# Start-up load ordering and constant semaphores, and prefetch of window start nodes on the scalar engine

A Trainium2 kernel in raw Bass, reviewed for correctness before it was run.

## The reference

~~~python
import numpy as np
import jax
import jax.numpy as jnp
def _softmax(x, axis=-1):
    return jax.nn.softmax(x, axis=axis)
def _gelu(x):
    return jax.nn.gelu(x, approximate=True)
def _silu(x):
    return jax.nn.silu(x)
def _sigmoid(x):
    return jax.nn.sigmoid(x)
def _layernorm(x, axis=-1, eps=1e-05):
    m = jnp.mean(x, axis=axis, keepdims=True)
    v = jnp.var(x, axis=axis, keepdims=True)
    return (x - m) / jnp.sqrt(v + eps)
def _scatter_add(tgt, idx, src, axis=0):
    return tgt.at[idx].add(src)
def _segment_sum(src, seg, n):
    return jax.ops.segment_sum(src, seg, n)
kernel_name = 'mk_gnn_resnorm_d2_gnn_r32_cc3522'
def setup_inputs(seed: int=0):
    np.random.seed(seed)
    _w = jnp.asarray
    def _rec_inputs():
        import jax
        import jax.numpy as jnp
        _gk = jax.random.key(seed)
        x = -0.0005121 + 1.001 * jax.random.normal(jax.random.fold_in(_gk, 1), (3125, 16), jnp.float32)
        _s = jax.random.randint(jax.random.fold_in(_gk, 2), (50000,), 0, 3125, jnp.int32)
        _d = jax.random.randint(jax.random.fold_in(_gk, 3), (50000,), 0, 3125, jnp.int32)
        _loop = jnp.arange(3125, dtype=jnp.int32)
        src = jnp.concatenate([_s, _d, _loop])
        dst = jnp.concatenate([_d, _s, _loop])
        _o = jnp.argsort(dst, stable=True)
        src = src[_o]
        dst = dst[_o]
        edge_attr_16 = -0.00010739 + 0.99994 * jax.random.normal(jax.random.fold_in(_gk, 12), (103125, 16), jnp.float32)
        edge_type_90 = jax.random.randint(jax.random.fold_in(_gk, 14), (103125,), 0, 90, jnp.int32)
        return (x, src, dst, edge_attr_16, edge_type_90)
    x, src, dst, edge_attr_16, edge_type_90 = _rec_inputs()
    def _L0_gnn_setup():
        import jax, jax.numpy as jnp
        import numpy as np
        N_NODES = 6250
        N_EDGES = 100000
        F_IN = 16
        N_CLASSES = 16
        def _gin_conv(x, src, dst, eps, wa, ba, wb, bb, n_nodes):
            agg = jax.ops.segment_sum(x[src], dst, num_segments=n_nodes)
            h = (1.0 + eps) * x + agg
            h = jax.nn.relu(h @ wa + ba) @ wb + bb
            return h
        key = jax.random.key(seed)
        ks = jax.random.split(key, 8)
        s = 1.0 / np.sqrt(F_IN)
        return {'x': jax.random.normal(ks[0], (N_NODES, F_IN), dtype=jnp.float32), 'edge_index': jax.random.randint(ks[1], (2, N_EDGES), 0, N_NODES, dtype=jnp.int32), 'eps1': jnp.zeros((), dtype=jnp.float32), 'w1a': jax.random.normal(ks[2], (F_IN, 16), dtype=jnp.float32) * s, 'b1a': jnp.zeros((16,), dtype=jnp.float32), 'w1b': jax.random.normal(ks[3], (16, 16), dtype=jnp.float32) * 0.25, 'b1b': jnp.zeros((16,), dtype=jnp.float32), 'eps2': jnp.zeros((), dtype=jnp.float32), 'w2a': jax.random.normal(ks[4], (16, N_CLASSES), dtype=jnp.float32) * 0.25, 'b2a': jnp.zeros((N_CLASSES,), dtype=jnp.float32), 'w2b': jax.random.normal(ks[5], (N_CLASSES, N_CLASSES), dtype=jnp.float32) * 0.25, 'b2b': jnp.zeros((N_CLASSES,), dtype=jnp.float32)}
    _L0_gnn_all = _L0_gnn_setup()
    _L0_gnn_in = {k: v for k, v in _L0_gnn_all.items() if k in ('eps1', 'w1a', 'b1a', 'w1b', 'b1b', 'eps2', 'w2a', 'b2a', 'w2b', 'b2b')}
    del _L0_gnn_all
    def _L1_gnn_setup():
        import jax, jax.numpy as jnp
        import numpy as np
        N, E, IN, OUT, R, B = (50000, 25000, 16, 16, 90, 30)
        key = jax.random.key(seed)
        ks = jax.random.split(key, 9)
        h = jax.random.normal(ks[0], (N, IN), dtype=jnp.float32)
        he = jax.random.normal(ks[1], (E, IN), dtype=jnp.float32)
        Ws = jax.random.normal(ks[2], (OUT, IN), dtype=jnp.float32) * 0.1
        Wa = jax.random.normal(ks[3], (1, 3 * OUT), dtype=jnp.float32) * 0.1
        weight = jax.random.normal(ks[4], (B, IN, OUT), dtype=jnp.float32) * 0.1
        w_comp = jax.random.normal(ks[5], (R, B), dtype=jnp.float32) * 0.1
        src = jax.random.randint(ks[6], (E,), 0, N)
        dst = jax.random.randint(ks[7], (E,), 0, N)
        rel_type = jax.random.randint(ks[8], (E,), 0, R)
        return {'h': h, 'he': he, 'Ws': Ws, 'Wa': Wa, 'weight': weight, 'w_comp': w_comp, 'src': src, 'dst': dst, 'rel_type': rel_type}
    _L1_gnn_all = _L1_gnn_setup()
    _L1_gnn_in = {k: v for k, v in _L1_gnn_all.items() if k in ('Ws', 'Wa', 'weight', 'w_comp')}
    del _L1_gnn_all
    return {'x': x, 'src': src, 'dst': dst, 'edge_attr_16': edge_attr_16, 'edge_type_90': edge_type_90, 'L0_gnn_eps1': _L0_gnn_in['eps1'], 'L0_gnn_w1a': _L0_gnn_in['w1a'], 'L0_gnn_b1a': _L0_gnn_in['b1a'], 'L0_gnn_w1b': _L0_gnn_in['w1b'], 'L0_gnn_b1b': _L0_gnn_in['b1b'], 'L0_gnn_eps2': _L0_gnn_in['eps2'], 'L0_gnn_w2a': _L0_gnn_in['w2a'], 'L0_gnn_b2a': _L0_gnn_in['b2a'], 'L0_gnn_w2b': _L0_gnn_in['w2b'], 'L0_gnn_b2b': _L0_gnn_in['b2b'], 'L1_gnn_Ws': _L1_gnn_in['Ws'], 'L1_gnn_Wa': _L1_gnn_in['Wa'], 'L1_gnn_weight': _L1_gnn_in['weight'], 'L1_gnn_w_comp': _L1_gnn_in['w_comp']}
def reference(x, src, dst, edge_attr_16, edge_type_90, L0_gnn_eps1, L0_gnn_w1a, L0_gnn_b1a, L0_gnn_w1b, L0_gnn_b1b, L0_gnn_eps2, L0_gnn_w2a, L0_gnn_b2a, L0_gnn_w2b, L0_gnn_b2b, L1_gnn_Ws, L1_gnn_Wa, L1_gnn_weight, L1_gnn_w_comp):
    import jax
    import jax.numpy as jnp
    def _L0_gnn_ref(x, edge_index, eps1, w1a, b1a, w1b, b1b, eps2, w2a, b2a, w2b, b2b):
        import jax, jax.numpy as jnp
        import numpy as np
        N_NODES = 6250
        N_EDGES = 100000
        F_IN = 16
        N_CLASSES = 16
        def _gin_conv(x, src, dst, eps, wa, ba, wb, bb, n_nodes):
            agg = jax.ops.segment_sum(x[src], dst, num_segments=n_nodes)
            h = (1.0 + eps) * x + agg
            h = jax.nn.relu(h @ wa + ba) @ wb + bb
            return h
        src, dst = (edge_index[0], edge_index[1])
        n = x.shape[0]
        h = jax.nn.relu(_gin_conv(x, src, dst, eps1, w1a, b1a, w1b, b1b, n))
        h = _gin_conv(h, src, dst, eps2, w2a, b2a, w2b, b2b, n)
        return jax.nn.log_softmax(h, axis=1)
    def _L1_gnn_ref(h, he, Ws, Wa, weight, w_comp, src, dst, rel_type):
        import jax, jax.numpy as jnp
        import numpy as np
        N, E, IN, OUT, R, B = (50000, 25000, 16, 16, 90, 30)
        n_nodes, in_dim = h.shape
        num_bases, _, out_dim = weight.shape
        num_rels = w_comp.shape[0]
        V = weight.reshape(in_dim, num_bases, out_dim)
        W_rel = jnp.matmul(w_comp, V).reshape(num_rels, in_dim, out_dim)
        h_src = h[src]
        z_src = h_src @ Ws.T
        z_dst = h[dst] @ Ws.T
        z_e = he @ Ws.T
        e = jnp.concatenate([z_src, z_e, z_dst], axis=1) @ Wa.T
        msg = jnp.einsum('ei,eio->eo', h_src, W_rel[rel_type]) * e
        h_out = jax.ops.segment_sum(msg, dst, num_segments=n_nodes)
        return h_out
    edge_index = jnp.stack([src, dst])
    x = _layernorm(x + _L0_gnn_ref(x, edge_index, L0_gnn_eps1, L0_gnn_w1a, L0_gnn_b1a, L0_gnn_w1b, L0_gnn_b1b, L0_gnn_eps2, L0_gnn_w2a, L0_gnn_b2a, L0_gnn_w2b, L0_gnn_b2b), axis=-1)
    x = _layernorm(x + _L1_gnn_ref(x, edge_attr_16, L1_gnn_Ws, L1_gnn_Wa, L1_gnn_weight, L1_gnn_w_comp, src, dst, edge_type_90), axis=-1)
    return x
_drawn_inputs = setup_inputs
def setup_inputs(seed=0):
    import zlib
    import numpy as np
    out = dict(_drawn_inputs(seed))
    spreads = {'L0_gnn_b1a': (0.0, 0.8),
     'L0_gnn_b1b': (0.0, 0.573),
     'L0_gnn_b2a': (0.0, 2.0),
     'L0_gnn_b2b': (0.0, 2.0)}
    factors = {}
    for name, (base, spread) in spreads.items():
        noise = np.random.default_rng([zlib.crc32(name.encode()), seed]).standard_normal(out[name].shape)
        drawn = base * np.exp(spread * noise) if base else spread * noise
        out[name] = jnp.asarray(drawn.astype(out[name].dtype))
    for name, factor in factors.items():
        out[name] = (out[name] * factor).astype(out[name].dtype)
    return out
~~~

## The kernel before

This version passed the check below.

Parts that the change does not touch are left out, as marked.

~~~python
import numpy as np
import concourse.bass as bass
import concourse.mybir as mybir
from contextlib import ExitStack
FP32 = mybir.dt.float32
BF16 = mybir.dt.bfloat16
FP16 = mybir.dt.float16
I32 = mybir.dt.int32
ALU = mybir.AluOpType
ACT = mybir.ActivationFunctionType
AX = mybir.AxisListType
P = 128
NODES, F = 3125, 16
EDGES = 103125
RELS, BASES = 90, 30
L = 8
B = 4
NODES_PAD = B * P * L
HI = -(-NODES // L)
FULL = NODES // (P * L)
LAST_P = (NODES - FULL * P * L) // L
LAST_L = NODES - FULL * P * L - LAST_P * L
TILES = -(-EDGES // P)
EDGE_BLOCKS = -(-TILES // P)
FULL_EB = TILES // P
LAST_T = EDGES // P - FULL_EB * P
LAST_E = EDGES - (FULL_EB * P + LAST_T) * P
CH = 13
CHUNKS = TILES // CH
assert CHUNKS * CH == TILES and CHUNKS % 2 == 0
PAD_DST = 8 * (HI + 100)
YW = F + 1
SLOTS = 6
KS = SLOTS * F
YCOLS = RELS * YW
YBANK = YCOLS // 3
EPS = 1e-5
NC = -(-NODES // P)
G = 2
W = 12
WINDOWS = TILES // G
CW = 13
WCHUNKS = WINDOWS // CW
assert WCHUNKS * CW * G == TILES and WCHUNKS % 2 == 1
SLOTS_W = 7
LO_GROUPS = ((0, 4), (4, 7), (7, 10), (10, 13))
LO_T = G * max(b - a for a, b in LO_GROUPS)
assert LO_GROUPS[-1][1] == CW
QW = 6
PAIRS = 3
assert QW % PAIRS == 0
FX = F + 1
QT, DT = QW * G, (CW - QW) * G
KC = 4
HC = -(-NC // KC)
DSTS = NODES + W - 1
NB = -(-NODES // 512)
ROWS_P = [P] * FULL + [LAST_P + (LAST_L > 0)]
# ... lines 59 to 72 left out
def build_gnn(nc, x, src, dst, attr, etype, eps1, w1a, b1a, w1b, b1b, eps2, w2a, b2a, w2b, b2b,
              ws, wa, weight, w_comp, ident_c, iota_hi_c, lane_l_c, slot_c, check_c, lane_c, out):
    h_tab = nc.dram_tensor("h_tab", [NODES_PAD, F], FP32, kind="Internal").ap()
    wp_tab = nc.dram_tensor("wp_tab", [3 * F * RELS, F], BF16, kind="Internal").ap()
    y_tab = nc.dram_tensor("y_tab", [sum(ROWS_P) * L * RELS, YW], FP32, kind="Internal").ap()
    x2_tab = nc.dram_tensor("x2_tab", [NODES_PAD, F], FP32, kind="Internal").ap()
    rem_tab = nc.dram_tensor("rem_tab", [EDGE_COLS * P], FP16, kind="Internal").ap()
    type_tab = nc.dram_tensor("type_tab", [EDGE_COLS * P], FP16, kind="Internal").ap()
    ctx = ExitStack()
    with ctx:
        def sb(name, shape, dt=FP32):
            return ctx.enter_context(nc.sbuf_tensor(name, shape, dt))
        def sem(name):
            return ctx.enter_context(nc.semaphore(name))
# ... lines 87 to 158 left out
        SRC, ROW, DHI, DLO = range(4)
# ... lines 160 to 202 left out
        spread_dig = carve([P, 2 * 2 * QT * P], FP16).rearrange("p (k d e) -> p k d e", k=2, d=2)
        src_oh = carve([P, 2 * KC * QT * P], BF16).rearrange("p (k c e) -> p k c e", k=2, c=KC)
        type_oh = carve([P, 2 * QT * P], BF16).rearrange("p (k e) -> p k e", k=2)
        distance = carve([P, QT * P], BF16)
        MW = 2 * F + 1
        mess = carve([P, 2 * CW * G * MW]).rearrange("p (k t w) -> p k t w", k=2, t=CW * G)
        picked = carve([P, 2 * G * HC * FX]).rearrange("p (k t h f) -> p k t h f", k=2, t=G, h=HC)
        prod = carve([P, 4 * G * F * F]).rearrange("p (t i o) -> p t i o", t=4 * G, i=F)
        x_src = carve([P, QT * FX]).rearrange("p (t f) -> p t f", t=QT)
        mscale = carve([P, CW * G])
        di_st = carve([P, 2 * DT], I32).rearrange("p (k t) -> p k t", k=2)
        lo_st = carve([P, 2 * CW * G]).rearrange("p (k t) -> p k t", k=2)
        lg_st = carve([P, 2 * CW * G]).rearrange("p (k t) -> p k t", k=2)
        gr_st = carve([P, 2 * QT]).rearrange("p (k t) -> p k t", k=2)
        PS = [ctx.enter_context(nc.psum_tensor(f"ps{k}", [P, 512], FP32)) for k in range(8)]
        s_const = sem("const_loaded")
        s_w = sem("weights_loaded")
        s_kron = sem("kron_loaded")
        s_x = sem("x_loaded")
        s_xc = sem("x_chunks_loaded")
        s_e = sem("edges_loaded")
        s_attr = [sem(f"attr_loaded{k}") for k in range(2)]
        s_attr_used = sem("attr_used")
        s_attr_sum = sem("attr_sum_step")
        s_pads = sem("pads_filled")
        s_dve = sem("dve_step")
        s_zero = sem("zeros_written")
        s_prep = sem("edges_split")
        s_rep = sem("small_operands_repeated")
        s_tr = sem("edges_transposed")
        s_tc = sem("edges_copied")
# ... lines 234 to 299 left out
        R = range(3)
# ... lines 301 to 320 left out
        def sorted_flag(eng):
            eng.wait_ge(s_flag, 1)
            return eng.value_load(flag_i[0:1, 0:1], min_val=0, max_val=1)
        def low(t):
            t %= CW * G
            i = next(i for i, (a, b) in enumerate(LO_GROUPS) if t < b * G)
            return win_lo[i][:, :, t - LO_GROUPS[i][0] * G]
        def freed(n, j):
            if j >= SLOTS_W:
                return n * CW + j - SLOTS_W
            if isinstance(n, int) and n == 0:
                return None
            return (n - 1) * CW + (j + SLOTS_W if j + SLOTS_W < CW else j)
        @block.sync
        def _(sp):
            sp.wait_ge(s_pads, 4)
            for a, t in ((src, src_i), (dst, dst_i), (etype, type_i)):
                for d, s in edge_rows(a.rearrange("(e w) -> e w", w=1), t, 1):
                    sp.dma_start(s, d).then_inc(s_e, 16)
            sp.dma_start(ident[:, :], ident_c).then_inc(s_const, 16)
            sp.dma_start(iota_hi[:, :], iota_hi_c.partition_broadcast(P)).then_inc(s_const, 16)
            sp.dma_start(iota_l[:, :], lane_l_c.partition_broadcast(P)).then_inc(s_const, 16)
            sp.dma_start(slot_mask[:, :], slot_c).then_inc(s_const, 16)
            sp.dma_start(check, check_c).then_inc(s_const, 16)
            sp.dma_start(lane[:, :], lane_c).then_inc(s_const, 16)
            for d, s in node_rows(x, xn):
                sp.dma_start(s, d).then_inc(s_x, 16)
            sp.wait_ge(s_pads, 5)
            top = (NC - 1) * P
            sp.dma_start(x_c[0][:, 0:NC - 1, :], x[0:top, :].rearrange("(c p) f -> p c f", p=P)).then_inc(s_xc, 16)
            sp.dma_start(x_c[0][0:NODES - top, NC - 1, :], x[top:NODES, :]).then_inc(s_xc, 16)
            sp.wait_ge(s_dig, 2)
            for k, t in enumerate((rem_tab, type_tab)):
                sp.dma_start(t.rearrange("(b t e) -> t b e", t=P, e=P),
                             digits[:, k, :].rearrange("p (b e) -> p b e", e=P)).then_inc(s_dig_out, 16)
# ... lines 356 to 384 left out
            def spread_digits(n, k):
                if not isinstance(n, int) or n >= 2:
                    sp.wait_ge(s_ohT, n - 1)
                    sp.wait_ge(s_dist, n - 1)
                for d, t in enumerate((rem_tab, type_tab)):
                    sp.dma_start(spread_dig[:, k, d, :],
                                 t[bass.ds(n * (CW * G * P), QT * P)].partition_broadcast(P)).then_inc(s_bc[k], 16)
            with sp.If(even > 0):
                spread_digits(0, 0)
# ... lines 394 to 412 left out
        def _(pool):
            pool.wait_ge(s_uc, 2)
            for n in range(ATTR_N):
                landed = sum(16 * len(list(attr_rows(attr, attr_ring[:, 0, :], *divmod(m, P // ATTR_E))))
                             for m in range(n % 2, n + 1, 2))
                pool.wait_ge(s_attr[n % 2], landed)
# ... lines 419 to 429 left out
            def gather(r, n, k, table, width):
                pool.wait_ge(s_idx[r], n + 1)
                if not isinstance(n, int) or n >= 2:
                    pool.wait_ge(s_ready[r], n - 1)
                pool.sem_inc(s_begun, 1)
                for j in range(CH):
                    pool.indirect_dma_start(
                        rows[:, k, j, 0:width], None, table,
                        bass.IndirectOffsetOnAxis(ap=idx_st[:, k, j:j + 1], axis=0),
                    ).then_inc(s_rows[r][k], 16)
            def gathers(r, table, width):
# ... lines 441 to 451 left out
            for k in range(3):
                pool.wait_ge(s_y_out[k], 16 * len(range(k, B * L, 3)))
            def gather_window_rows(n, k):
                pool.wait_ge(s_di, n + 1)
                if not isinstance(n, int) or n >= 2:
                    pool.wait_ge(s_scat, n - 1)
                pool.sem_inc(s_begun, 1)
                for j in range(DT):
                    pool.indirect_dma_start(
                        mess[:, k, QT + j, F:MW], None, y_tab,
                        bass.IndirectOffsetOnAxis(ap=di_st[:, k, j:j + 1], axis=0),
                    ).then_inc(s_r3[k], 16)
            with pool.If(even > 0):
                gather_window_rows(0, 0)
                gather_window_rows(1, 1)
                with pool.Fori(2, WCHUNKS - 1, 2) as n:
                    gather_window_rows(n, 0)
                    gather_window_rows(n + 1, 1)
                gather_window_rows(WCHUNKS - 1, 0)
            with pool.Else():
                gathers(2, y_tab, YW)
        @block.scalar
        def _(act):
            act.dma_start(ws_sb[:, :], ws).then_inc(s_w, 16)
            act.dma_start(wa_sb[:, :], wa.rearrange("a (k o) -> (a o) k", k=3),
                          allow_slow_non_contiguous=True).then_inc(s_w, 16)
            act.dma_start(comp_sb, w_comp).then_inc(s_w, 16)
            act.dma_start(v_sb, weight.rearrange("b i o -> (b i o)").rearrange(
                "(i b o) -> b i o", i=F, b=BASES)).then_inc(s_w, 16)
            for k, a in enumerate((eps1, eps2)):
                act.dma_start(eps[:, k:k + 1], a.partition_broadcast(P)).then_inc(s_w, 16)
            for k, a in enumerate((b1a, b1b, b2a, b2b)):
                act.dma_start(bias[:, k, :], a.partition_broadcast(P)).then_inc(s_w, 16)
            for k, a in enumerate((w1a, w1b, w2a, w2b)):
                act.dma_start(w_lin[:, k, :], a).then_inc(s_w, 16)
            into = {SRC: src_idx, ROW: row_idx[:, :], DHI: dst_hl[:, 0, :], DLO: dst_hl[:, 1, :]}
            for g, (k, at, width) in enumerate(EDGE_T):
                act.wait_ge(s_tr, g + 1)
                nc.scalar.copy(into[k][:, at:at + width], PS[g % 2][:, 0:width]).then_inc(s_tc, 1)
# ... lines 491 to 506 left out
            def stage(r, n, k, which):
                if not isinstance(n, int) or n >= 2:
                    act.wait_ge(s_rows[r][k], 8 * CH * (n - k))
                act.copy(idx_st[:, k, :], which[:, bass.ds(n * CH, CH)]).then_inc(s_idx[r], 1)
                if not isinstance(n, int) or n >= 2:
                    act.wait_ge(s_ready[r], n - 1)
                act.copy(meta_st[:, k, 0:2, :], dst_hl[:, :, bass.ds(n * CH, CH)]).then_inc(s_meta[r], 1)
                if r == 2:
                    act.copy(meta_st[:, k, 2, :], logit[:, bass.ds(n * CH, CH)]).then_inc(s_meta[r], 1)
            def stages(r, which):
                stage(r, 0, 0, which)
                stage(r, 1, 1, which)
                with act.Fori(2, CHUNKS, 2) as n:
                    stage(r, n, 0, which)
                    stage(r, n + 1, 1, which)
            def stage_keys(n, k):
                if not isinstance(n, int) or n >= 2:
                    act.wait_ge(s_oh, (n - 1) * CW)
                act.copy(low_st[:, k, :], low_prev[:, bass.ds(n, 1), :].rearrange("p a t -> p (a t)")).then_inc(s_keys, 1)
                act.copy(key_st[:, k, :], key[:, bass.ds(n * CW * G, CW * G)]).then_inc(s_keys, 1)
            def windows(n, k):
                _, at = nc.values_load_multi_w_load_instructions(
                    first[0:1, bass.ds(n, 1), 0:CW].rearrange("a n w -> a (n w)"),
                    engines=(mybir.EngineType.Activation,), min_val=0, max_val=NODES - 1,
                    skip_runtime_bounds_check_because="the flag is up only for node numbers")
                for j in range(CW):
                    act.wait_ge(s_win, n * CW + j + 1)
                    if not isinstance(n, int) or n * CW + j >= 1:
                        act.wait_ge(s_cop, n * CW + j)
                    nc.scalar.copy(counts[:, :, bass.ds(at[j], W)],
                                   PS[j % SLOTS_W][:, 0:W * NC].rearrange("p (d c) -> p c d", c=NC)).then_inc(s_cop, 1)
                    if j == CW // 2:
                        if not isinstance(n, int) or n + 2 < WCHUNKS:
                            stage_keys(n + 2, k)
            def dense_copy(r):
                for q in range(0, NB, 2):
                    act.wait_ge(s_den, (r * NB) + q + 1)
                    n = min(512, NODES - q * 512)
                    nc.scalar.copy(sum_t[0:3 * F, q * 512:q * 512 + n], PS[q][0:3 * F, 0:n]).then_inc(s_dca, 1)
            even = sorted_flag(act)
            with act.If(even > 0):
                act.wait_ge(s_tc, len(EDGE_T))
                stage_keys(0, 0)
                stage_keys(1, 1)
                windows(0, 0)
                with act.Fori(1, WCHUNKS - 3, 2) as n:
                    windows(n, 1)
                    windows(n + 1, 0)
                windows(WCHUNKS - 2, 1)
                windows(WCHUNKS - 1, 0)
                dense_copy(0)
                dense_copy(1)
            with act.Else():
                stages(0, src_idx)
                act.wait_ge(s_ready[0], CHUNKS)
                stages(1, src_idx)
                act.wait_ge(s_ready[1], CHUNKS)
            act.wait_ge(s_sm, 1)
            nc.scalar.activation(t2[:, :, :], t1[:, :, :], ACT.Exp).then_inc(s_exp, 1)
            act.wait_ge(s_sum, 1)
            nc.scalar.activation(st2[:, :], st1[:, :], ACT.Ln).then_inc(s_ln, 1)
            act.wait_ge(s_var, 1)
            nc.scalar.activation(st2[:, :], st1[:, :], ACT.Sqrt).then_inc(s_sqrt, 1)
# ... lines 570 to 579 left out
            def stage_chunk(n, k):
                if not isinstance(n, int) or n >= 2:
                    act.wait_ge(s_r3[k], 8 * DT * (n - k))
                act.copy(di_st[:, k, :], row_idx[:, bass.ds(n * (CW * G) + QT, DT)]).then_inc(s_di, 1)
                if not isinstance(n, int) or n >= 2:
                    act.wait_ge(s_msg, n - 1)
                act.copy(lo_st[:, k, :], local[:, bass.ds(n * (CW * G), CW * G)]).then_inc(s_st3, 1)
                act.copy(lg_st[:, k, :], logit[:, bass.ds(n * (CW * G), CW * G)]).then_inc(s_st3, 1)
                act.copy(gr_st[:, k, :], group[:, bass.ds(n, 1), :].rearrange("p a t -> p (a t)")).then_inc(s_st3, 1)
            def type_one_hot(n, k):
                act.wait_ge(s_bc[k], 16 * (n - k + 2))
                if not isinstance(n, int) or n >= 1:
                    act.wait_ge(s_type, n)
                nc.scalar.activation(distance, spread_dig[:, k, 1, :], ACT.Abs, bias=lane[:, KC + L:KC + L + 1]
                                     ).then_inc(s_dist, 1)
                if not isinstance(n, int) or n >= 2:
                    act.wait_ge(s_g, (n - 1) * QW)
                act.wait_ge(s_dist, n + 1)
                nc.scalar.activation(type_oh[:, k, :], distance, ACT.Relu, scale=-1.0,
                                     bias=lane[:, KC + L + 1:]).then_inc(s_type, 1)
            def copy_sums(n, k):
                _, at = nc.values_load_multi_w_load_instructions(
                    first[0:1, bass.ds(n, 1), 0:CW].rearrange("a n w -> a (n w)"),
                    engines=(mybir.EngineType.Activation,), min_val=0, max_val=NODES - 1,
                    skip_runtime_bounds_check_because="the flag is up only for node numbers")
                act.wait_ge(s_scat, n + 1)
                for j in range(CW):
                    o = PS[2 * PAIRS][0:2 * F, j * W:(j + 1) * W]
                    act.wait_ge(s_c3, n * CW + j + 1)
                    nc.scalar.activation(sums[:, bass.ds(at[j], 1)], o[:, 0:1], ACT.Identity,
                                         bias=sums[:, bass.ds(at[j], 1)])
                    nc.scalar.copy(sums[:, bass.ds(at[j] + 1, W - 1)], o[:, 1:W]).then_inc(s_c3, 1)
            with act.If(even > 0):
                type_one_hot(0, 0)
                for k in range(3):
                    act.wait_ge(s_y_out[k], 16 * len(range(k, B * L, 3)))
                stage_chunk(0, 0)
                stage_chunk(1, 1)
# ... lines 618 to 635 left out
        def _(dve):
            count = [0]
            v = nc.vector
            def chain(ins):
                count[0] += 1
                ins.then_inc(s_dve, 1)
                dve.wait_ge(s_dve, count[0])
            v.memset(dst_i[:, FULL_EB, :], PAD_DST).then_inc(s_pads, 1)
            v.memset(src_i[:, FULL_EB, :], 0).then_inc(s_pads, 1)
# ... lines 645 to 647 left out
            v.memset(agg_n[:, FULL, :], 0.0)
            v.memset(key_prev[:, 0:1], NO_KEY)
            v.memset(zeros, 0.0).then_inc(s_zero, 1)
            dve.wait_ge(s_e, 16 * 9)
            raw3 = [raw[:, k, :].rearrange("p (b e) -> p b e", b=EDGE_BLOCKS) for k in range(4)]
            v.tensor_scalar(hi_i, dst_i, 3, None, ALU.arith_shift_right)
            v.tensor_scalar(lo_i, dst_i, L - 1, None, ALU.bitwise_and)
            chain(v.tensor_copy(raw3[SRC], src_i))
            v.tensor_copy(raw3[DHI], hi_i)
            v.tensor_copy(raw3[DLO], lo_i).then_inc(s_prep, 1)
            dve.wait_ge(s_w, 16 * 14)
            v.tensor_copy(ws_rep[:, :, :], ws_sb[:, :].rearrange("o (a i) -> o a i", a=1)
                          .broadcast_to([F, SLOTS, F]))
            v.tensor_copy(wa_rep[:, :, :], wa_sb[:, :].rearrange("o (k a) -> o k a", a=1)
                          .broadcast_to([F, 3, P]))
            dve.wait_ge(s_const, 16 * 6)
            v.tensor_copy(sel, ident[0:F, 0:F].rearrange("i (a f) -> i a f", a=1)
                          .broadcast_to([F, L, F])).then_inc(s_rep, 1)
            v.tensor_scalar(eps[:, :], eps[:, :], 1.0, None, ALU.add)
            dve.wait_ge(s_prep, 1)
            v.tensor_scalar(raw3[ROW], raw3[SRC], float(RELS), None, ALU.mult)
            chain(v.tensor_scalar(hi_i, src_i, KC * P - 1, None, ALU.bitwise_and))
            v.tensor_tensor(raw3[ROW], raw3[ROW], type_i, ALU.add).then_inc(s_prep, 1)
            dve.wait_ge(s_u, 1)
            v.tensor_copy(compT, PS[3][0:BASES, 0:RELS]).then_inc(s_uc, 1)
            v.tensor_copy(u_rows[:, :, :], PS[2][:, 0:3 * F].rearrange("p (k f) -> p k f", k=3)).then_inc(s_uc, 1)
            v.tensor_copy(u_src[:, :], PS[2][0:KS, 64:65]).then_inc(s_uc, 1)
            dve.wait_ge(s_uc, 3)
            for k in range(4):
                last = v.tensor_tensor(kron[:, k, :].rearrange("p (l o) -> p l o", l=L),
                                       PS[2][:, 192 + k * F:192 + (k + 1) * F].rearrange(
# ... lines 679 to 689 left out
            v.tensor_tensor(t_parts[:, 2, :], t_rest, t_parts[:, 1, :], ALU.subtract).then_inc(s_split_t, 1)
            dve.wait_ge(s_tc, len(EDGE_T) // 2)
            v.scalar_tensor_tensor(out=dst_t, in0=dst_hl[:, 0, :], scalar=float(L), in1=dst_hl[:, 1, :],
                                   op0=ALU.mult, op1=ALU.add).then_inc(s_dt, 1)
            dve.wait_ge(s_tc, len(EDGE_T) * 3 // 4)
            for q, shift in enumerate((7, 9)):
                v.tensor_scalar(src_digits[:, q, :], src_idx[:, 0:TILES], shift, None,
                                ALU.arith_shift_right).then_inc(s_int, 1)
            v.tensor_scalar(src_digits[:, 2, :], src_idx[:, 0:TILES], P - 1, None, ALU.bitwise_and).then_inc(s_int, 1)
            dve.wait_ge(s_first, 1)
            v.tensor_reduce(tmp2[:, 0:1], PS[6][:, :], AX.X, ALU.min)
# ... lines 701 to 705 left out
            chain(v.tensor_tensor(w1(tmp), w1(dst_t[:, 0:TILES]),
                                  w1(firsts)[:, :, 0:1].broadcast_to([P, WINDOWS, G]), ALU.subtract))
            chain(v.tensor_scalar(local[:, :], tmp, float(NO_KEY // NC), None, ALU.min))
            chain(v.tensor_scalar(tmp, tmp, float(NO_KEY // NC), float(NC), ALU.min, ALU.mult))
            dve.wait_ge(s_intc, 3)
# ... lines 711 to 716 left out
            v.tensor_copy(low_prev[:, :, CW * G:], key_prev.rearrange("p (n w) -> p n w", n=WCHUNKS))
            chain(v.tensor_copy(first[0:1, :, 0:CW], firsts[0:1, 0:TILES].rearrange(
                "a (n w q) -> a n w q", w=CW, q=G)[:, :, :, 0]))
            f1 = firsts[0:1, :]
# ... lines 721 to 724 left out
            v.tensor_scalar(tmp[0:1, gp:gp + 1], fw[:, gp:gp + 1], -1.0, float(NODES), ALU.mult, ALU.add)
            chain(v.tensor_scalar(flag_f[:, 1:2], fw[:, 0:1], 0.0, None, ALU.is_equal))
            chain(v.tensor_reduce(flag_f[:, 2:3], tmp[0:1, 0:WINDOWS], AX.X, ALU.max))
            dve.wait_ge(s_dminT, 1)
            chain(v.tensor_reduce(flag_f[:, 3:4], PS[2][0:1, 128:256], AX.X, ALU.min))
            v.tensor_scalar(flag_f[:, 4:5], flag_f[:, 0:1], 1.0, None, ALU.is_ge)
            v.tensor_scalar(flag_f[:, 5:6], flag_f[:, 2:3], float(W - 1), None, ALU.is_le)
            chain(v.tensor_scalar(flag_f[:, 6:7], flag_f[:, 3:4], 0.0, None, ALU.is_ge))
            chain(v.tensor_tensor(flag_f[:, 4:5], flag_f[:, 4:5], flag_f[:, 5:6], ALU.mult))
            chain(v.tensor_tensor(flag_f[:, 6:7], flag_f[:, 6:7], flag_f[:, 1:2], ALU.mult))
            chain(v.tensor_tensor(flag_f[:, 4:5], flag_f[:, 4:5], flag_f[:, 6:7], ALU.mult))
            v.tensor_copy(ident_bf[:, :], ident[:, :])
            dve.wait_ge(s_iota, 2)
            dve.wait_ge(s_dig_out, 32)
            dve.wait_ge(s_t_out, 16 * 3)
            v.tensor_copy(flag_i[:, :], flag_f[:, 4:5]).then_inc(s_flag, 1)
            def source_vector():
# ... lines 742 to 747 left out
                then(v.tensor_tensor(u_part[:, 2:3], u_src[:, :], u_part[:, 1:2], ALU.subtract), 4)
                then(v.tensor_scalar(u_part[:, 3:4], u_part[:, 0:1], slot_mask[:, 0:1], None, ALU.mult), 5)
                for q in (1, 2):
                    then(v.scalar_tensor_tensor(out=u_part[:, 3:4], in0=u_part[:, q:q + 1],
                                                scalar=slot_mask[:, q:q + 1], in1=u_part[:, 3:4],
                                                op0=ALU.mult, op1=ALU.add), 5 + q)
            def window_chunk(n, k):
                dve.wait_ge(s_keys, 2 * n + 2)
                if not isinstance(n, int) or n >= 2:
                    dve.wait_ge(s_win, (n - 1) * CW)
                v.tensor_tensor(win_prev[:, k], iota_w, prev_st[:, k, :].rearrange("p (a w) -> p a w", a=1)
# ... lines 759 to 867 left out
            def gin(r, cur):
# ... lines 869 to 873 left out
                linear(2 * r)
                v.tensor_scalar(t1[:, :, :], t1[:, :, :], 0.0, None, ALU.max).then_inc(s_in, 1)
                linear(2 * r + 1)
            def layer_norm(o, i, k):
# ... lines 878 to 899 left out
            gin(0, xn)
            v.tensor_scalar(hn[:, :, :], t1[:, :, :], 0.0, None, ALU.max).then_inc(s_h1, 1)
            dve.wait_ge(s_h1, 1)
            with dve.If(even > 0):
# ... lines 904 to 984 left out
            STEPS = QW + QW // 2
            def messages(n, k, ahead=True):
                dve.wait_ge(s_st3, 3 * n + 3)
                if not isinstance(n, int) or n >= 2:
# ... lines 989 to 995 left out
                def step(name, w, ins):
                    order[name, w] = len(order) + 1
                    ins.then_inc(s_w3, 1)
                def after(name, w):
# ... lines 1000 to 1022 left out
                for w in range(QW):
# ... lines 1024 to 1028 left out
                    if w >= 2 and w % 2 == 0:
                        fold(w - 1)
                    if ahead and w < PAIRS:
                        source_one_hots(n + 1, 1 - k, w)
                v.tensor_tensor(mscale[:, 0:QT], x_src[:, :, F], lg_st[:, k, 0:QT], ALU.add).then_inc(s_sc, 1)
# ... lines 1034 to 1043 left out
            with dve.If(even > 0):
                for i in range(PAIRS):
                    source_one_hots(0, 0, i)
                for k in range(3):
                    dve.wait_ge(s_y_out[k], 16 * len(range(k, B * L, 3)))
                v.memset(sums[:, 0:1], 0.0).then_inc(s_c3, 1)
                messages(0, 0)
                messages(1, 1)
                with dve.Fori(2, WCHUNKS - 1, 2) as n:
                    messages(n, 0)
                    messages(n + 1, 1)
                messages(WCHUNKS - 1, 0, ahead=False)
                v.memset(t1[:, FULL, :], 0.0)
                v.memset(t2[:, FULL, :], 0.0).then_inc(s_s12, 1)
# ... lines 1058 to 1065 left out
            with dve.Else():
                for k in range(3):
                    dve.wait_ge(s_y_out[k], 16 * len(range(k, B * L, 3)))
                dve.wait_ge(s_wr, 16)
                edges(2, 2)
                v.tensor_copy(t1[:, :, :], PS[2][:, :].rearrange("p (b c) -> p b c", b=B)).then_inc(s_s12, 1)
                v.tensor_copy(t2[:, :, :], PS[3][:, :].rearrange("p (b c) -> p b c", b=B)).then_inc(s_s12, 1)
            dve.wait_ge(s_s12, 2)
            chain(v.tensor_tensor(flat(t2), flat(t2), row(st2), ALU.mult))
            chain(v.tensor_tensor(t1[:, :, :], t1[:, :, :], t2[:, :, :], ALU.add))
            chain(v.tensor_tensor(t1[:, :, :], t1[:, :, :], x2n[:, :, :], ALU.add))
            layer_norm(t1, t1, 2).then_inc(s_res, 1)
        @block.tensor
        def _(pe):
            mm, tr = nc.tensor.matmul, nc.tensor.transpose
            pe.wait_ge(s_const, 16 * 6)
            pe.wait_ge(s_prep, 1)
            for g, (k, at, width) in enumerate(EDGE_T):
                if k == ROW:
                    pe.wait_ge(s_prep, 2)
                if g >= 2:
                    pe.wait_ge(s_tc, g - 1)
                for q in range(width // P):
                    last = tr(PS[g % 2][:, q * P:(q + 1) * P], raw[:, k, at + q * P:at + (q + 1) * P], ident[:, :])
                last.then_inc(s_tr, 1)
                if g == 1:
                    pe.wait_ge(s_rep, 1)
                    for k in range(3):
                        mm(PS[2][:, k * F:(k + 1) * F], wa_rep[:, k, :], ws_sb[:, :], start=True, stop=True)
                    mm(PS[2][0:KS, 64:65], ws_rep[:, :, :].rearrange("o s i -> o (s i)"), wa_sb[:, 0:1],
                       start=True, stop=True)
                    mm(PS[2][:, 192:192 + 4 * F], sel.rearrange("i l f -> i (l f)"),
                       w_lin.rearrange("i k o -> i (k o)"), start=True, stop=True)
                    tr(PS[3][0:BASES, 0:RELS], comp_sb, ident[0:RELS, 0:RELS]).then_inc(s_u, 1)
                if g == FIRSTS_AFTER:
                    pe.wait_ge(s_tc, len(EDGE_T) // 2)
                    for k, (at, n) in enumerate(((0, 512), (512, TILES - 512))):
                        for h in range(2):
                            d = dst_hl[:, h, :]
                            mm(PS[4 + k][:, 0:n], check[:, h, 0, :], d[:, at:at + n], start=(h == 0), stop=(h == 1))
                            mm(PS[6 + k][:, 0:n], check[:, h, 1, :], d[:, at:at + n], start=(h == 0), stop=False)
                            last = mm(PS[6 + k][:, 0:n], check[:, h, 2, :], d[:, at + 1:at + 1 + n],
                                      start=False, stop=(h == 1))
                    last.then_inc(s_first, 1)
                if g == 3:
                    pe.wait_ge(s_uc, 1)
                    mm(PS[3][0:RELS, 128:128 + F * F], compT, v_sb.rearrange("b i o -> b (i o)"),
                       start=True, stop=True).then_inc(s_t, 1)
            pe.wait_ge(s_dmin, 1)
            tr(PS[2][0:1, 128:256], tmp2[:, 2:3], ident[:, :]).then_inc(s_dminT, 1)
            def window_chunk(n, k):
                pe.wait_ge(s_prev, n + 1)
                for j in range(CW):
                    s, used = j % SLOTS_W, freed(n, j)
                    pe.wait_ge(s_oh, n * CW + j + 1)
                    if used is not None:
                        pe.wait_ge(s_cop, used + 1)
                    has_prev = not isinstance(n, int) or n * CW + j >= 1
                    o = PS[s][:, 0:W * NC]
                    for q in range(G):
                        last = mm(o, low(G * j + q), win_key[:, s, q, :], start=(q == 0),
                                  stop=(q == G - 1 and not has_prev))
                    if has_prev:
                        last = mm(PS[s][:, 0:NC], low(G * j - 1), win_prev[:, k, :, j],
                                  start=False, stop=True)
                    last.then_inc(s_win, 1)
            def dense(r):
# ... lines 1133 to 1135 left out
                def by_node(b):
                    pe.wait_ge(s_dca, r * len(range(0, NB, 2)) + b + 1)
                    pe.wait_ge(s_dcv, r * len(range(1, NB, 2)) + min(b + 1, len(range(1, NB, 2))))
                    m = ROWS_P[b]
                    for l in range(L):
                        at = b * P * L + l
                        last = tr(PS[b][0:m, l * 3 * F:(l + 1) * 3 * F],
                                  sum_t[0:3 * F, at:at + (m - 1) * L + 1:L], ident[0:3 * F, 0:3 * F])
                    last.then_inc(s_denT, 1)
                for q in range(NB):
# ... lines 1146 to 1153 left out
            def edges(r, halves):
                for h in range(halves):
                    mm(PS[h][:, 0:HI], zeros[:, 0:P], zeros[:, 0:HI], start=True, stop=False)
                def chunk(n, k):
                    pe.wait_ge(s_ready[r], n + 1)
                    for j in range(CH):
                        for h in range(halves):
                            for q in range(3):
                                last = mm(PS[h][:, 0:HI], spread[:, k, j, 3 * h + q, :], oh_hi[:, k, j, 0:HI],
                                          start=False, stop=False)
                    last.then_inc(s_used[r], 1)
                with pe.Fori(0, CHUNKS, 2) as n:
                    chunk(n, 0)
                    chunk(n + 1, 1)
                for h in range(halves):
                    last = mm(PS[h][:, 0:HI], zeros[:, 0:P], zeros[:, 0:HI], start=False, stop=True)
                last.then_inc(s_agg[r], 1)
                pe.wait_ge(s_aggc[r], 1)
                for h in range(halves):
                    for b in range(B):
                        last = tr(PS[2 + h][:, b * P:(b + 1) * P], agg_sb[:, h, b * P:(b + 1) * P], ident[:, :])
                last.then_inc(s_aggT[r], 1)
            n_in = [0]
            def linear(k):
                n_in[0] += 1
                pe.wait_ge(s_in, n_in[0])
                for b in range(B):
                    last = tr(PS[4][:, b * P:(b + 1) * P], t1[:, b, :], ident[:, :])
                last.then_inc(s_inT, 1)
                pe.wait_ge(s_hT, n_in[0])
                for b in range(B):
                    last = mm(PS[3][:, b * P:(b + 1) * P], hT[:, b, :], kron[:, k, :], start=True, stop=True)
                last.then_inc(s_lin, 1)
            even = sorted_flag(pe)
# ... lines 1188 to 1231 left out
            def gather_window(n, k, w):
# ... lines 1233 to 1252 left out
                last.then_inc(s_g, 1)
            def sum_windows(n, k, windows):
                if windows[0] == 0:
                    pe.wait_ge(s_msg, n + 1)
# ... lines 1257 to 1262 left out
                if windows[-1] == CW - 1:
                    last.then_inc(s_scat, 1)
            def gather_and_sum(n, k, ahead=True):
                for w in range(PAIRS, QW):
                    gather_window(n, k, w)
# ... lines 1268 to 1295 left out
EDGE_COLS = EDGE_BLOCKS * P
GATHERS = [(0, 0)] + [(c, s) for c in range(1, KC) for s in range(3)] + [(0, 1), (0, 2)]
W_PARTS = (0, 1, 2, 0, 1, 0)
FIRSTS_AFTER = 5
NO_KEY = 2000
ATTR_E = 16
ATTR_N = EDGE_COLS // ATTR_E
EDGE_T = [(k, at, min(512, EDGE_COLS - at)) for k in (2, 3, 0, 1) for at in range(0, EDGE_COLS, 512)]
# ... lines 1304 to 1312 left out
_INS = ['x', 'src', 'dst', 'edge_attr_16', 'edge_type_90', 'L0_gnn_eps1', 'L0_gnn_w1a', 'L0_gnn_b1a',
# ... lines 1314 to 1334 left out
def kernel(**inputs):
# ... lines 1336 to 1339 left out
    for name in _INS:
# ... lines 1341 to 1344 left out
        args.append(nc.dram_tensor(f"in_{name}", a.shape, mybir.dt.from_np(a.dtype), kind="ExternalInput").ap())
    for name, a in shape_constants().items():
        arrays[f"const_{name}"] = a
        args.append(nc.dram_tensor(f"const_{name}", a.shape, mybir.dt.from_np(a.dtype), kind="ExternalInput").ap())
    args.append(nc.dram_tensor("out_0", (NODES, F), FP32, kind="ExternalOutput").ap())
# ... lines 1350 to 1353 left out
~~~

## The change

The change shortens the start of the kernel and one stall in the sorted path. The identity matrix gets its own semaphore, so TensorE can begin the edge transposes without waiting for the other five constants, and the weight loads are held back until most of the edge loads have landed. In the window loop, ScalarE loads the next chunk's first-node registers between the count copies of the current chunk. The second chunk of each trip then starts without a burst of register loads.

~~~diff
--- before.py
+++ after.py
@@ -214,8 +214,9 @@
         lo_st = carve([P, 2 * CW * G]).rearrange("p (k t) -> p k t", k=2)
         lg_st = carve([P, 2 * CW * G]).rearrange("p (k t) -> p k t", k=2)
         gr_st = carve([P, 2 * QT]).rearrange("p (k t) -> p k t", k=2)
         PS = [ctx.enter_context(nc.psum_tensor(f"ps{k}", [P, 512], FP32)) for k in range(8)]
+        s_ident = sem("identity_loaded")
         s_const = sem("const_loaded")
         s_w = sem("weights_loaded")
         s_kron = sem("kron_loaded")
         s_x = sem("x_loaded")
@@ -336,9 +337,9 @@
             sp.wait_ge(s_pads, 4)
             for a, t in ((src, src_i), (dst, dst_i), (etype, type_i)):
                 for d, s in edge_rows(a.rearrange("(e w) -> e w", w=1), t, 1):
                     sp.dma_start(s, d).then_inc(s_e, 16)
-            sp.dma_start(ident[:, :], ident_c).then_inc(s_const, 16)
+            sp.dma_start(ident[:, :], ident_c).then_inc(s_ident, 16)
             sp.dma_start(iota_hi[:, :], iota_hi_c.partition_broadcast(P)).then_inc(s_const, 16)
             sp.dma_start(iota_l[:, :], lane_l_c.partition_broadcast(P)).then_inc(s_const, 16)
             sp.dma_start(slot_mask[:, :], slot_c).then_inc(s_const, 16)
             sp.dma_start(check, check_c).then_inc(s_const, 16)
@@ -471,8 +472,9 @@
             with pool.Else():
                 gathers(2, y_tab, YW)
         @block.scalar
         def _(act):
+            act.wait_ge(s_e, 16 * 6)
             act.dma_start(ws_sb[:, :], ws).then_inc(s_w, 16)
             act.dma_start(wa_sb[:, :], wa.rearrange("a (k o) -> (a o) k", k=3),
                           allow_slow_non_contiguous=True).then_inc(s_w, 16)
             act.dma_start(comp_sb, w_comp).then_inc(s_w, 16)
@@ -523,13 +525,15 @@
                 if not isinstance(n, int) or n >= 2:
                     act.wait_ge(s_oh, (n - 1) * CW)
                 act.copy(low_st[:, k, :], low_prev[:, bass.ds(n, 1), :].rearrange("p a t -> p (a t)")).then_inc(s_keys, 1)
                 act.copy(key_st[:, k, :], key[:, bass.ds(n * CW * G, CW * G)]).then_inc(s_keys, 1)
-            def windows(n, k):
-                _, at = nc.values_load_multi_w_load_instructions(
-                    first[0:1, bass.ds(n, 1), 0:CW].rearrange("a n w -> a (n w)"),
+            def first_nodes(n, j, count):
+                return nc.values_load_multi_w_load_instructions(
+                    first[0:1, bass.ds(n, 1), j:j + count].rearrange("a n w -> a (n w)"),
                     engines=(mybir.EngineType.Activation,), min_val=0, max_val=NODES - 1,
-                    skip_runtime_bounds_check_because="the flag is up only for node numbers")
+                    skip_runtime_bounds_check_because="the flag is up only for node numbers")[1]
+            def windows(n, k, at=None, ahead=False):
+                at, coming = at or first_nodes(n, 0, CW), []
                 for j in range(CW):
                     act.wait_ge(s_win, n * CW + j + 1)
                     if not isinstance(n, int) or n * CW + j >= 1:
                         act.wait_ge(s_cop, n * CW + j)
@@ -537,8 +541,11 @@
                                    PS[j % SLOTS_W][:, 0:W * NC].rearrange("p (d c) -> p c d", c=NC)).then_inc(s_cop, 1)
                     if j == CW // 2:
                         if not isinstance(n, int) or n + 2 < WCHUNKS:
                             stage_keys(n + 2, k)
+                    elif ahead:
+                        coming += first_nodes(n + 1, len(coming), 1 + (j == CW // 2 + 1))
+                return coming
             def dense_copy(r):
                 for q in range(0, NB, 2):
                     act.wait_ge(s_den, (r * NB) + q + 1)
                     n = min(512, NODES - q * 512)
@@ -549,10 +556,10 @@
                 stage_keys(0, 0)
                 stage_keys(1, 1)
                 windows(0, 0)
                 with act.Fori(1, WCHUNKS - 3, 2) as n:
-                    windows(n, 1)
-                    windows(n + 1, 0)
+                    coming = windows(n, 1, ahead=True)
+                    windows(n + 1, 0, coming)
                 windows(WCHUNKS - 2, 1)
                 windows(WCHUNKS - 1, 0)
                 dense_copy(0)
                 dense_copy(1)
@@ -659,9 +666,9 @@
             v.tensor_copy(ws_rep[:, :, :], ws_sb[:, :].rearrange("o (a i) -> o a i", a=1)
                           .broadcast_to([F, SLOTS, F]))
             v.tensor_copy(wa_rep[:, :, :], wa_sb[:, :].rearrange("o (k a) -> o k a", a=1)
                           .broadcast_to([F, 3, P]))
-            dve.wait_ge(s_const, 16 * 6)
+            dve.wait_ge(s_const, 16 * 5)
             v.tensor_copy(sel, ident[0:F, 0:F].rearrange("i (a f) -> i a f", a=1)
                           .broadcast_to([F, L, F])).then_inc(s_rep, 1)
             v.tensor_scalar(eps[:, :], eps[:, :], 1.0, None, ALU.add)
             dve.wait_ge(s_prep, 1)
@@ -1077,9 +1084,9 @@
             layer_norm(t1, t1, 2).then_inc(s_res, 1)
         @block.tensor
         def _(pe):
             mm, tr = nc.tensor.matmul, nc.tensor.transpose
-            pe.wait_ge(s_const, 16 * 6)
+            pe.wait_ge(s_ident, 16)
             pe.wait_ge(s_prep, 1)
             for g, (k, at, width) in enumerate(EDGE_T):
                 if k == ROW:
                     pe.wait_ge(s_prep, 2)
@@ -1098,8 +1105,9 @@
                        w_lin.rearrange("i k o -> i (k o)"), start=True, stop=True)
                     tr(PS[3][0:BASES, 0:RELS], comp_sb, ident[0:RELS, 0:RELS]).then_inc(s_u, 1)
                 if g == FIRSTS_AFTER:
                     pe.wait_ge(s_tc, len(EDGE_T) // 2)
+                    pe.wait_ge(s_const, 16 * 5)
                     for k, (at, n) in enumerate(((0, 512), (512, TILES - 512))):
                         for h in range(2):
                             d = dst_hl[:, h, :]
                             mm(PS[4 + k][:, 0:n], check[:, h, 0, :], d[:, at:at + n], start=(h == 0), stop=(h == 1))
~~~

## The check

The check is the build for the chip, then a run in the instruction-level simulator with its race detector on. The run must end, and the outputs must be finite and agree with the reference within bounds. The ways it can end:

A. it passes
B. a data race: two accesses to the same memory (SBUF, PSUM or DRAM) that nothing orders, a PSUM bank conflict among them
C. a semaphore race: a wait that different increments can meet, or an increment or clear that is not ordered with a wait and can change what the wait sees
D. deadlock or hang: instructions wait on each other for ever, whether the build finds the cycle, the simulator stops, or the run times out
E. NaN or inf turns up in an output or on the way
F. wrong values: finite, but they differ from the reference by more than the check allows
G. a read of memory that was never written or still holds another tile's data, or an access out of bounds
H. the build refuses the kernel: no space, an operand or instruction that the hardware rules do not allow, or a check of the builder such as low-precision accumulation
I. the chip stops the program with an error

## The review, before the run

**Prefetch of first nodes.** With `ahead=True`, trips j=0..5 load one value each (6). Trip j=6 stages keys and loads none. Trip j=7 loads `1 + (j == CW // 2 + 1)` = 2, and j=8..12 load five, which gives 13 = CW.
- `len(coming)` gives consecutive offsets, and `at or first_nodes(...)` uses the list whenever it is not empty.
- WCHUNKS is 31. `Fori(1, 28, 2)` covers chunks 1..28, and 29 and 30 follow separately, as before.
- `first` is complete before `s_flag`, which ScalarE waits for.
- One register dies per copy as one is loaded, so the live count stays near 14. A small build risk remains.

**Deadlock.** The new `act.wait_ge(s_e, 16 * 6)` needs SP's edge loads, which need only `s_pads`. The visible pad increments come from DVE before it waits for `s_w`. PE's later `s_const` wait needs five loads that SP issues without depending on PE. No cycle.

**PE constants.** Transposes read `ident` after `pe.wait_ge(s_ident, 16)`. `check` is first read at g=5, after `pe.wait_ge(s_const, 16 * 5)`. `sel`, the weights and `comp_sb` come through `s_rep`, which DVE raises after waiting for all 14 weight loads. Safe.

**`s_const` total.** Five loads remain, so 80 is the full total and the wait is unambiguous.

**`s_e` on ScalarE.** `edge_rows` gives three pieces per array: 6 full blocks, 37 tiles, 85 edges. Three arrays make nine DMAs, 144 in all, and DVE correctly waits for `16 * 9`. ScalarE now waits for 96 while all nine may be in flight on one semaphore.
- Nothing between the sixth and seventh DMA waits for completion. The pieces differ in shape, so they may use different numbers of DMA engines.
- The Trainium skill's page "DMA: Bandwidth & Descriptors" says that completion is not FIFO per issuing engine and that early increments of a later DMA can fill the count of an earlier one.
- So 96 can be met by many mixtures of the nine loads, and the last 48 are unordered with the wait.
- Every other DMA wait visible here is either for a full total (`s_w` 14, `s_dig_out` 32) or uses one semaphore per slot (`s_bc[k]`, `s_rows[r][k]`, `s_y_out[k]`, `s_r3[k]`).
- As a throttle the wait guards no data, but a detector that judges waits themselves can reject it.

**`ident` on DVE.** DVE moved from `s_const, 16 * 6` to `16 * 5` and then runs `v.tensor_copy(sel, ident[0:F, 0:F]...)`. The load of `ident` now increments only `s_ident`, and DVE never waits for that.
- No indirect path through `s_e`, `s_w` or PE exists by then. `s_e` and `s_w` are other loads, and PE has signalled nothing that DVE has waited for.
- The five counted DMAs follow `ident` on the same queue, which usually makes it land first. Queue order is not a completion wait, so a happens-before detector sees a write and a read with no edge.
- The later `ident_bf` copy is safe, because it follows `s_dminT` from PE.

**Which comes first.** The partial wait on `s_e` resolves at the start of ScalarE's program. DVE reaches `sel` only after `s_e` is 144 and `s_w` is 224, and the `s_w` loads are issued after that partial wait. If both are flagged, the semaphore fault appears first. If the detector treats one queue's DMAs as ordered, both vanish and the version passes.

**Numerics.** No arithmetic changed. The simulator most likely lands `ident` in time, so wrong values or NaN are unlikely.

The place that deserves the least trust is `act.wait_ge(s_e, 16 * 6)`, with the missing `s_ident` wait before the `sel` copy next.

Chances: A 15%, B 36%, C 43%, D 1%, E 1%, F 1%, G 1%, H 2%, I 0%.
Forecast: C

## The result

The version failed with a semaphore race.

~~~text
SemaphoreRace: Activation (I-1735) waits for semaphore $106 edges_loaded >= 96, which can be met by SP (I-53) (incremented it to 16), SP (I-54) (incremented it to 32), SP (I-55) (incremented it to 48), SP (I-56) (incremented it to 64), SP (I-57) (incremented it to 80), SP (I-58) (incremented it to 96) and also by SP (I-56) (incremented it to 64), SP (I-57) (incremented it to 80), SP (I-58) (incremented it to 96), SP (I-59) (incremented it to 112), SP (I-60) (incremented it to 128), SP (I-61) (incremented it to 144): on hardware the wait may pass after either.
~~~

## The repair

A later version passed the same check. Against the failing version:

~~~diff
--- before.py
+++ after.py
@@ -467,19 +467,19 @@
                 gather_window_rows(1, 1)
                 with pool.Fori(2, WCHUNKS - 1, 2) as n:
                     gather_window_rows(n, 0)
                     gather_window_rows(n + 1, 1)
                 gather_window_rows(WCHUNKS - 1, 0)
             with pool.Else():
                 gathers(2, y_tab, YW)
         @block.scalar
         def _(act):
-            act.wait_ge(s_e, 16 * 6)
+            act.wait_ge(s_e, 16 * 9)
             act.dma_start(ws_sb[:, :], ws).then_inc(s_w, 16)
             act.dma_start(wa_sb[:, :], wa.rearrange("a (k o) -> (a o) k", k=3),
                           allow_slow_non_contiguous=True).then_inc(s_w, 16)
             act.dma_start(comp_sb, w_comp).then_inc(s_w, 16)
             act.dma_start(v_sb, weight.rearrange("b i o -> (b i o)").rearrange(
                 "(i b o) -> b i o", i=F, b=BASES)).then_inc(s_w, 16)
             for k, a in enumerate((eps1, eps2)):
                 act.dma_start(eps[:, k:k + 1], a.partition_broadcast(P)).then_inc(s_w, 16)
             for k, a in enumerate((b1a, b1b, b2a, b2b)):
@@ -661,18 +661,19 @@
             v.tensor_scalar(lo_i, dst_i, L - 1, None, ALU.bitwise_and)
             chain(v.tensor_copy(raw3[SRC], src_i))
             v.tensor_copy(raw3[DHI], hi_i)
             v.tensor_copy(raw3[DLO], lo_i).then_inc(s_prep, 1)
             dve.wait_ge(s_w, 16 * 14)
             v.tensor_copy(ws_rep[:, :, :], ws_sb[:, :].rearrange("o (a i) -> o a i", a=1)
                           .broadcast_to([F, SLOTS, F]))
             v.tensor_copy(wa_rep[:, :, :], wa_sb[:, :].rearrange("o (k a) -> o k a", a=1)
                           .broadcast_to([F, 3, P]))
+            dve.wait_ge(s_ident, 16)
             dve.wait_ge(s_const, 16 * 5)
             v.tensor_copy(sel, ident[0:F, 0:F].rearrange("i (a f) -> i a f", a=1)
                           .broadcast_to([F, L, F])).then_inc(s_rep, 1)
             v.tensor_scalar(eps[:, :], eps[:, :], 1.0, None, ALU.add)
             dve.wait_ge(s_prep, 1)
             v.tensor_scalar(raw3[ROW], raw3[SRC], float(RELS), None, ALU.mult)
             chain(v.tensor_scalar(hi_i, src_i, KC * P - 1, None, ALU.bitwise_and))
             v.tensor_tensor(raw3[ROW], raw3[ROW], type_i, ALU.add).then_inc(s_prep, 1)
             dve.wait_ge(s_u, 1)
~~~

## Which parts matter

Each of these was run through the same check:

- only the part of the repair at lines 476 to 476 (from `act.wait_ge(s_e, 16 * 6)`) of the failing version: passed the check
- only the part of the repair at lines 670 to 670 (from `dve.wait_ge(s_const, 16 * 5)`) of the failing version: failed with a semaphore race, as before

## Why

**The fault.** ScalarE's program begins with `act.wait_ge(s_e, 16 * 6)`. SP raises `s_e` in the loop over `src`, `dst` and `etype`, with `sp.dma_start(s, d).then_inc(s_e, 16)` for each piece. That makes nine loads, 16 × 9 = 144 in all, which is also the total DVE waits for in `dve.wait_ge(s_e, 16 * 9)`. The tool names the same nine as I-53 to I-61.

SP issues all nine back to back after `sp.wait_ge(s_pads, 4)`. No wait in the loop separates one load from the next. The target 96 is six increments of 16, and nine loads can supply six increments in many ways.

The tool prints two of them. One is I-53 to I-58, the first six, which in loop order are the pieces of `src` and `dst`. The other is I-56 to I-61, the last six, which are `dst` and `etype`. In the second case the three `src` loads need not have finished when the wait passes. Reaching 96 therefore does not say which arrays have arrived, and the check rejects a wait that different increments can meet.

**What removes it.** The repair changes the wait to `act.wait_ge(s_e, 16 * 9)`. At 144 every increment is needed, so only one set can meet it. The separate runs settle this: the change at line 476 alone passed, and the change at line 670 alone failed with the same race.

This is a cure, because the wait now has one meaning: all edge loads have landed. The price in the code is that the weight loads start only after all nine edge loads have landed instead of at a count of 96. How much time that costs is not shown.

**What does not matter for this message.** The added `dve.wait_ge(s_ident, 16)` does not touch `s_e`, and the check passes without it. It still gives DVE's read of `ident` a wait on that load's own semaphore. After the change `ident` raises only `s_ident`, and DVE read `ident[0:F, 0:F]` for `sel` after waiting for `s_const` at 80, which counts five other loads. Before the change the wait for 96 on `s_const` included `ident`.

The prefetch in `windows`, PE's `pe.wait_ge(s_ident, 16)` and its later `s_const` wait are the same in the version that passed.

**Not settled.** Why the check accepted the `sel` read without a wait on `s_ident` is not shown. The checker may count the five later loads on SP's queue as ordering `ident`; no run tests that. Dropping the new ScalarE wait, as in the earlier version that passed, would also remove this race; in combination with the rest of the change that was not run.

## On a chip

The early pass at 96 would probably do no harm on a chip: the weight loads behind it write other buffers, and the earlier version issued them with no wait and passed the check. The Trainium skill's page "DMA: Bandwidth & Descriptors" supports the checker's premise, since DMAs in flight on one semaphore can fill each other's counts. What the missing `s_ident` wait on DVE, which the check let through, does on a chip was not run.

## The review in hindsight

The forecast was right. The deciding step was counting nine loads and a total of 144 against the wait for 96, and seeing that "Nothing between the sixth and seventh DMA waits for completion." The review also saw that the wait guards no data and that a detector could reject it all the same.

There is one real flaw. On the `sel` copy the review wrote that "a happens-before detector sees a write and a read with no edge", and it gave a data race 36%. The run with only line 476 repaired passed, so this check does not object there.

The review also tied the two suspicions together: "If the detector treats one queue's DMAs as ordered, both vanish and the version passes." In the runs the two came apart. The wait on `s_e` was rejected although its loads share SP's queue, while the `ident` read was accepted. The sentence is conditional, so the runs do not refute it, but one finding turned out not to imply the other. The missing `s_ident` wait that it named is still one that the repair adds.

## What to carry to other kernels

When a wait is added on a semaphore that several DMAs raise, compare its target with everything that can be in flight at that point. A target below the total of loads that are in flight together can be met by different sets of them, and here the check rejected such a wait although it was only a throttle. Wait for the whole total, or give the subset its own semaphore. When a load moves to a new semaphore, find every reader of its buffer and add the new wait wherever the read is not already ordered behind the load, for example through another engine: here the check stayed silent about a reader that had lost its wait.
